# A change to a kernel

A Trainium2 kernel in Tile for eight cores. Each change is traced through the code before it is run; then its result is given, and at the end why.

## The inputs

From the reference program:

~~~python
kernel_name = 'mk_seq_postln_d2_jaxref_r8_f1b0a7'
~~~

The reference program's inputs, by name, type and shape, before any split over the cores:

~~~text
L0_attn_x: bfloat16 [8, 512, 128]
L0_attn_ln_w: bfloat16 [128]
L0_attn_ln_b: bfloat16 [128]
L0_attn_Wq: bfloat16 [128, 64]
L0_attn_Wk: bfloat16 [128, 64]
L0_attn_Wv: bfloat16 [128, 128]
L0_attn_gk_w1: bfloat16 [128, 16]
L0_attn_gk_w2: bfloat16 [16, 64]
L0_attn_gk_b2: bfloat16 [64]
L0_attn_Wg: bfloat16 [128, 128]
L0_attn_rms_w: bfloat16 [8]
L0_attn_Wo: bfloat16 [128, 128]
L0_attn_W1: bfloat16 [128, 256]
L0_attn_b1: bfloat16 [256]
L0_attn_W2: bfloat16 [256, 128]
L0_attn_b2: bfloat16 [128]
L0_ffn_router_w: bfloat16 [8, 128]
L0_ffn_experts_bias: bfloat16 [8]
L0_ffn_w1: bfloat16 [8, 128, 256]
L0_ffn_w3: bfloat16 [8, 128, 256]
L0_ffn_w2: bfloat16 [8, 256, 128]
L0_ffn_sw1: bfloat16 [1, 128, 256]
L0_ffn_sw3: bfloat16 [1, 128, 256]
L0_ffn_sw2: bfloat16 [1, 256, 128]
L1_attn_w_qkv: bfloat16 [384, 128]
L1_attn_w_fc: bfloat16 [128, 128]
L1_attn_b_fc: bfloat16 [128]
L1_attn_gamma: bfloat16 [128]
L1_attn_beta: bfloat16 [128]
L1_ffn_w1: bfloat16 [128, 512]
L1_ffn_b1: bfloat16 [512]
L1_ffn_w2: bfloat16 [512, 128]
L1_ffn_b2: bfloat16 [128]
~~~

## The kernel

This version passes the check below.

~~~python
import numpy as np
from contextlib import ExitStack
from concourse.kernels.custom_comms.operand import get_peer_info
from concourse.libnrt import ArmIdentity
from concourse import mybir
F32 = mybir.dt.float32
F16 = mybir.dt.float16
BF = mybir.dt.bfloat16
U32 = mybir.dt.uint32
I32 = mybir.dt.int32
A = mybir.AluOpType
AF = mybir.ActivationFunctionType
AX = mybir.AxisListType.X
EPS = 1e-5
VS = 1.0 / 16.0
def input_shard_spec():
    return {"L0_attn_x": (("core_a", "core_b", "hbm"), None, None)}
def kernel(tc, ins, outs):
    nc = tc.nc
    V, S, P, PE = nc.vector, nc.scalar, nc.gpsimd, nc.tensor
    out = outs[0]
    c16 = np.zeros((128, 648), np.float16)
    c16[:, :128] = np.eye(128)
    c16[:, 128:256] = 1.0
    c16[:, 256:264] = np.arange(8)
    c16[:, 264:392] = 0.5 * np.eye(128)
    c16[:, 392:520] = (np.eye(128) * 0x3F80).astype(np.uint16).view(np.float16)
    c16[:, 520:648] = np.eye(128) - 1.0 / 128
    sel = np.zeros((2, 64, 2, 4, 16, 8), np.float16)
    for a in range(2):
        for h in range(16):
            for k in range(4):
                sel[a, h * 4 + k, a, k, h, :] = 1.0
    c16_d = nc.inline_tensor(c16, name="c16_const")
    sel_d = nc.inline_tensor(np.concatenate([sel.reshape(128, 1024), np.full((128, 128), 1.0 / 128, np.float16)], 1), name="sel_const")
    with ExitStack() as outer, ExitStack() as es:
        ep = outer.enter_context(tc.sbuf_pool(name="exchange", bufs=1))
        mine = [ep.tile([128, 256], BF, name=f"mine{a}") for a in range(2)]
        every = [ep.tile([128, 8, 2, 128], BF, name=f"every{a}") for a in range(2)]
        es.enter_context(tc.block(schedule_with_timeline_sim=True))
        cp = es.enter_context(tc.sbuf_pool(name="const", bufs=1))
        wp = es.enter_context(tc.sbuf_pool(name="work", bufs=2))
        bk = [es.enter_context(tc.psum_pool(name=f"bank{i}", bufs=1)) for i in range(8)]
        G, U, M = (bk[0], bk[3]), (bk[1], bk[4]), (bk[2], bk[5])
        X = (bk[6], bk[7])
        def ct(shape, dt, name):
            return cp.tile(shape, dt, name=name)
        def ps(pool, name, shape=(128, 2, 256), dt=F32):
            return pool.tile(list(shape), dt, name=name, tag="t")
        def mm(o, l, r, start=False, stop=False):
            return PE.matmul(o, l, r, start=start, stop=stop, skip_group_check=True)
        x = ct([128, 2, 2, 128], BF, "x")
        xin = ins["L0_attn_x"][0].rearrange("(a p i) d -> p a i d", a=2, i=2)
        rows = ct([2, 128], BF, "rows")
        rows2 = ct([1, 128], BF, "rows2")
        b1r = ct([1, 256], BF, "b1r")
        fb1r = ct([128, 512], BF, "fb1r")
        sy, ac, po = nc.sync.dma_start, nc.scalar.dma_start, nc.gpsimd.dma_start
        c16t = ct([128, 648], F16, "c16t")
        def load(name, shape, src, eng=sy):
            t = ct(shape, BF, name)
            eng(out=t[:], in_=src)
            return t
        sy(out=x[:, 0], in_=xin[:, 0])
        ac(out=x[:, 1], in_=xin[:, 1])
        sy(out=c16t[:], in_=c16_d[:])
        ET = mybir.EngineType
        es.enter_context(tc.manual_schedule(engines={ET.DVE, ET.PE, ET.Activation, ET.Pool}))
        wz = ct([128, 256], F16, "wz")
        P.memset(wz[:], 0.0)
        w12 = ct([128, 256], F16, "w12")
        P.memset(w12[:], 0.0)
        c40 = ct([128, 1], F32, "c40")
        P.memset(c40[:], 40.0)
        mhalf = ct([128, 2], F32, "mhalf")
        P.memset(mhalf[:], -0.5)
        sall = ct([128, 28, 9], F32, "sall")
        P.memset(sall[:, :, 6:8], 0.0)
        P.memset(sall[:, :, 8:9], 128 * EPS)
        stt = [sall[:, n, :] for n in range(28)]
        sqs = [ct([128, 32, 9], F32, f"sq{a}") for a in range(2)]
        for t in sqs:
            P.memset(t[:, :, 8:9], 8 * EPS * (0.5 / VS) ** -2)
        gw1 = load("gw1", [128, 16], ins["L0_attn_gk_w1"][:, :], po)
        gw2 = load("gw2", [16, 64], ins["L0_attn_gk_w2"][:, :], po)
        sy(out=rows[0:1, :], in_=ins["L0_attn_ln_w"][None, :])
        ac(out=rows[1:2, :], in_=ins["L0_attn_ln_b"][None, :])
        gb2 = ct([1, 2, 64], BF, "gb2")
        sy(out=gb2[:], in_=ins["L0_attn_gk_b2"][None, None, :].to_broadcast([1, 2, 64]))
        wk = load("wk", [128, 64], ins["L0_attn_Wk"][:, :])
        wv = load("wv", [128, 128], ins["L0_attn_Wv"][:, :])
        wq = load("wq", [128, 64], ins["L0_attn_Wq"][:, :])
        selt = ct([128, 1152], F16, "selt")
        mean = selt[:, 1024:1152]
        sy(out=selt[:], in_=sel_d[:])
        sy(out=rows2[0:1, :].rearrange("p (a b) -> p a b", a=16),
           in_=ins["L0_attn_rms_w"][None, None, :].to_broadcast([1, 16, 8]))
        rw = load("rw", [8, 128], ins["L0_ffn_router_w"][:, :])
        wg = load("wg", [128, 128], ins["L0_attn_Wg"][:, :])
        wo = load("wo", [128, 128], ins["L0_attn_Wo"][:, :])
        sy(out=b1r[:], in_=ins["L0_attn_b1"][None, :])
        w1 = load("w1", [128, 256], ins["L0_attn_W1"][:, :])
        w2 = load("w2", [128, 2, 128], ins["L0_attn_W2"].rearrange("(j p) d -> p j d", p=128))
        b2 = load("b2", [1, 128], ins["L0_attn_b2"][None, :])
        eb = load("eb", [1, 8], ins["L0_ffn_experts_bias"][None, :])
        mw1 = ct([128, 9, 256], BF, "mw1")
        mw3 = ct([128, 9, 256], BF, "mw3")
        mw2 = ct([128, 9, 2, 128], BF, "mw2")
        sy(out=mw1[:, 8, :], in_=ins["L0_ffn_sw1"][0])
        sy(out=mw3[:, 8, :], in_=ins["L0_ffn_sw3"][0])
        sy(out=mw2[:, 8], in_=ins["L0_ffn_sw2"][0].rearrange("(j p) d -> p j d", p=128))
        for a in range(0, 8, 2):
            sy(out=mw1[:, a:a + 2, :], in_=ins["L0_ffn_w1"][a:a + 2].rearrange("e d h -> d e h"))
            sy(out=mw3[:, a:a + 2, :], in_=ins["L0_ffn_w3"][a:a + 2].rearrange("e d h -> d e h"))
            for e in (a, a + 1):
                sy(out=mw2[:, e], in_=ins["L0_ffn_w2"][e].rearrange("(j p) d -> p j d", p=128))
        wv1 = load("wv1", [128, 128], ins["L1_attn_w_qkv"][256:384, :])
        wfc = load("wfc", [128, 128], ins["L1_attn_w_fc"][:, :])
        bfc = load("bfc", [1, 128], ins["L1_attn_b_fc"][None, :])
        gam = load("gam", [128, 128], ins["L1_attn_gamma"][None, :].to_broadcast([128, 128]))
        bet = load("bet", [128, 128], ins["L1_attn_beta"][None, :].to_broadcast([128, 128]))
        fw1 = load("fw1", [128, 512], ins["L1_ffn_w1"][:, :])
        fw2 = load("fw2", [128, 4, 128], ins["L1_ffn_w2"].rearrange("(j p) d -> p j d", p=128))
        sy(out=fb1r[:], in_=ins["L1_ffn_b1"][None, :].to_broadcast([128, 512]))
        fb2 = load("fb2", [128, 128], ins["L1_ffn_b2"][None, :].to_broadcast([128, 128]))
        S.preload_act_table_set("natural_log_exp_and_others")
        ident, ones, iota8 = c16t[:, 0:128], c16t[:, 128:256], c16t[:, 256:264]
        half, identb = c16t[:, 264:392], c16t[:, 392:520].bitcast(BF)
        center = c16t[:, 520:648]
        act_table = S.preload_act_table
        def order_after(later, earlier):
            tc.add_manual_dep(later.ins, earlier.ins.name,
                              mybir.DependencyInfo(mybir.DependencyClass.NoSync, mybir.DependencyReason.DATA),
                              reason="activation table order")
        def ln_stats(srcs, nm, mid=None):
            mv = wp.tile([128, 2, 2], F32, name=nm + "mv", tag="mv", bufs=6)
            rs = wp.tile([128, 2], F32, name=nm + "rs", tag="rs", bufs=6)
            sts = [stt.pop() for _ in range(2)]
            for i in range(2):
                V.bn_stats(sts[i][:, 0:6], srcs[i])
            if mid:
                mid()
            for i in range(2):
                V.bn_aggr(mv[:, i, :], sts[i])
            P.tensor_tensor(rs[:], mv[:, :, 1], mhalf[:], A.pow)
            return mv, rs
        def ln_sqrt(srcs, nm, mid=None, gap=None):
            mv = wp.tile([128, 2, 2], F32, name=nm + "mv", tag="mv", bufs=6)
            rs = wp.tile([128, 2], F32, name=nm + "rs", tag="rs", bufs=6)
            sts = [stt.pop() for _ in range(2)]
            for i in range(2):
                V.bn_stats(sts[i][:, 0:6], srcs[i])
            if mid:
                mid()
            V.bn_aggr(mv[:, 0, :], sts[0])
            if gap:
                gap()
            V.bn_aggr(mv[:, 1, :], sts[1])
            S.activation(rs[:], mv[:, :, 1], AF.Sqrt)
            return mv, rs
        def ln_lnexp(srcs, nm):
            mv = wp.tile([128, 2, 2], F32, name=nm + "mv", tag="mv", bufs=6)
            rs = wp.tile([128, 2], F32, name=nm + "rs", tag="rs", bufs=6)
            sts = [stt.pop() for _ in range(2)]
            for i in range(2):
                V.bn_stats(sts[i][:, 0:6], srcs[i])
            for i in range(2):
                V.bn_aggr(mv[:, i, :], sts[i])
            inv_sqrt(rs[:], mv[:, :, 1])
            return mv, rs
        def inv_sqrt(dst, src):
            S.activation(dst, src, AF.Ln)
            S.activation(dst, dst, AF.Exp, scale=-0.5)
        def ln_rec(mr):
            V.reciprocal(mr[1][:], mr[1][:])
        def ln_apply(dst, srcs, mr):
            mv, rs = mr
            return [V.tensor_scalar(dst[i], srcs[i], mv[:, i, 0:1], rs[:, i:i + 1], A.subtract, A.mult)
                    for i in range(2)]
        def tp2(pool, src, nm):
            tp = ps(pool, nm, (128, 256), F16)
            for i in range(2):
                PE.transpose(tp[:, i * 128:(i + 1) * 128], src[:, i, :], ident)
            return tp
        def warm_pe(bank, n):
            t = ps(bank, "fill", (128, 256))
            for _ in range(n):
                mm(t[:], ident, mw1[:, 8, :], True, True)
        def flat(t):
            return t.rearrange("p i d -> p (i d)")
        late = {}
        xn, xT, hT, vts, avfs, hls = ([None, None] for _ in range(6))
        hs = [None, None]
        vec = ct([128, 2], F32, "vec")
        vec2 = ct([128, 1], F32, "vec2")
        wos = ct([128, 128], F16, "wos")
        w1s = ct([128, 256], F16, "w1s")
        lbh = ct([128, 1], F16, "lbh")
        r8 = float(np.sqrt(8.0))
        rwt = ct([128, 8], BF, "rwt")
        lw, lb = vec[:, 0:1], vec[:, 1:2]
        def fill(bank, n):
            t = ps(bank, "fill0", (128, 256))
            for _ in range(n):
                mm(t[:], wz[:, 0:128], wz[:], True, True)
        fill(M[1], 13)
        def apply1(a, i):
            V.tensor_scalar(hs[a][:, i, :], x[:, a, i, :], mr[a][0][:, i, 0:1], mr[a][1][:, i:i + 1], A.subtract, A.mult)
        def htp(a, i):
            mm(htps[a][:, i:256:2], hs[a][:, i, :], ident, True, True)
        htps = []
        for a in range(2):
            hs[a] = wp.tile([128, 2, 128], F16, name="h", tag="h")
            hT[a] = wp.tile([128, 256], F16, name="hT", tag="hT")
        mr = [ln_lnexp([x[:, 0, i, :] for i in range(2)], "l1")]
        g1p = ps(G[1], "g1p", (16, 128), BF)
        PE.transpose(g1p[:], gw1[:], identb[:])
        g1t = ct([16, 128], BF, "g1t")
        S.copy(g1t[:], g1p[:])
        fill(M[1], 1)
        mr.append(ln_lnexp([x[:, 1, i, :] for i in range(2)], "l1"))
        htps.append(ps(M[0], "hTp", (128, 256)))
        for i in range(2):
            apply1(0, i)
            htp(0, i)
        vp = ps(X[0], "vp", (128, 2), BF)
        PE.transpose(vp[:], rows[:], identb[0:2, 0:2])
        w12p = ps(U[1], "w12p", (128, 128))
        mm(w12p[:], g1t[:], gw2[:, None, :].to_broadcast([16, 2, 64]), True, True)
        S.copy(vec[:], vp[:])
        S.copy(lbh[:], vp[:, 1:2])
        S.copy(w12[:].rearrange("p (q c) -> p q c", q=4)[:, 0:4:3, :], w12p[:].rearrange("p (q c) -> p q c", q=2))
        S.activation(hT[0][:], htps[0][:], AF.Identity, bias=lb, scale=lw)
        fill(U[0], 2)
        htps.append(ps(M[1], "hTp", (128, 256)))
        for i in range(2):
            apply1(1, i)
            htp(1, i)
        V.tensor_scalar(hT[1][:], htps[1][:], lw, lb, A.mult, A.add)
        wke = ct([128, 4, 16, 8], BF, "wke")
        wqe = ct([128, 4, 16, 8], BF, "wqe")
        for w, we in ((wk, wke), (wq, wqe)):
            P.tensor_copy(we[:], w[:].rearrange("p (h k) -> p k h", k=4)[:, :, :, None].to_broadcast([128, 4, 16, 8]))
        P.tensor_tensor(w1s[:], w1[:], lw.to_broadcast([128, 256]), A.mult)
        za = ct([128, 256], F32, "za")
        nl = ct([128, 256], F16, "nl")
        vpp = [None, None]
        def vproj(a):
            vps = ps(M[a], "vps", (128, 256))
            mm(vps[:], wv[:], hT[a][:], True, True)
            vpp[a] = vps
        def v_evac(a):
            vps = vpp[a]
            vts[a] = wp.tile([128, 256], F16, name="vt", tag="vt")
            V.tensor_scalar(vts[a][:], vps[:], VS, None, A.mult)
        kps, kts, kvs, qps, qts, aps, ops = {}, {}, {}, {}, {}, {}, {}
        def qk_mm(dst, bank, nm, w, a, j):
            t = ps(bank, nm)
            for i in range(2):
                mm(t[:, i, :], w[:, 2 * j + i].rearrange("p a b -> p (a b)"), hT[a][:], True, True)
            dst[a, j] = t
        def kp_mm(a, j):
            qk_mm(kps, G[a], "kp", wke, a, j)
        def qp_mm(a, j, bank=None):
            qk_mm(qps, bank or M[a], "qp", wqe, a, j)
        def evac(dst, src, a, j, nm):
            t = wp.tile([128, 2, 256], F16, name=nm, tag=nm)
            S.copy(t[:], src[a, j][:])
            dst[a, j] = t
        def kv_mul(eng, src, a, j):
            kv = wp.tile([128, 2, 256], F16, name="kv", tag="kv", bufs=4)
            eng.tensor_tensor(kv[:], src[a, j][:], vts[a][:, None, :].to_broadcast([128, 2, 256]), A.mult)
            kvs[a, j] = kv
        def ap_mm(a, j, bank):
            ap = ps(bank, "ap")
            for i in range(2):
                k = 4 * a + 2 * j + i
                mm(ap[:, i, :], selt[:, k * 128:(k + 1) * 128], nl[:], True, True)
            aps[a, j] = ap
        def decay(a, j):
            dec = ct([128, 2, 256], F32, f"dec{a}{j}")
            S.activation(dec[:], aps[a, j][:], AF.Exp, scale=1.0 / 16.0)
            aps[a, j] = dec
        sts = [ct([128, 4, 256], F16, f"state{a}") for a in range(2)]
        pts = [ct([128, 4, 256], F16, f"pt{a}") for a in range(2)]
        def scan(a, j, i):
            k = 2 * j + i
            V.tensor_tensor_scan(sts[a][:, k, :], aps[a, j][:, i, :], kvs[a, j][:, i, :],
                                 0.0 if a == 0 else sts[0][:, k, 255:256], A.mult, A.add)
        def pt_mul(eng, a, j):
            eng.tensor_tensor(pts[a][:, 2 * j:2 * j + 2, :], qts[a, j][:], sts[a][:, 2 * j:2 * j + 2, :], A.mult)
        def op_mm(a):
            op = ps(U[a], "op", (128, 256))
            for i in range(2):
                for k in range(4):
                    mm(op[:, i * 128:(i + 1) * 128], pts[a][:, k, i:256:2], ident, k == 0, k == 3)
            ops[a] = op
        gu = ct([128, 2, 256], F32, "gu")
        gt = ct([128, 2, 256], F32, "gt")
        gsg = ct([128, 2, 256], F32, "gsg")
        def small_weights():
            vp2 = ps(X[1], "vp2", (128, 1), BF)
            PE.transpose(vp2[:], rows2[:], identb[0:1, 0:1])
            V.tensor_scalar(vec2[:], vp2[:], r8, None, A.mult)
            rwp = ps(X[0], "rwp", (128, 8), BF)
            PE.transpose(rwp[:], rw[:], identb[0:8, 0:8])
            V.tensor_copy(rwt[:], rwp[:])
        def gate_in():
            gp = ps(G[0], "gp")
            for b in range(2):
                for i in range(2):
                    mm(gp[:, b, i * 128:(i + 1) * 128], hT[b][:, i:256:2], wg[:], True, True)
            gps.append(gp)
        gps = []
        zp = ps(U[0], "zp", (128, 256))
        mm(zp[:], gb2[:].rearrange("p a b -> p (a b)"), ones[0:1, 0:1].to_broadcast([1, 256]), True)
        mm(zp[:], w12[:, 0:128], hT[0][:])
        vproj(0)
        kp_mm(0, 0)
        mm(zp[:], w12[:, 128:256], hT[1][:], False, True)
        S.activation(za[:], zp[:], AF.Abs)
        S.activation(za[:], za[:], AF.Exp, scale=-1.0)
        S.activation(za[:], za[:], AF.Ln, bias=1.0)
        v_evac(0)
        vproj(1)
        kv_mul(V, kps, 0, 0)
        kp_mm(1, 0)
        qp_mm(0, 0)
        v_evac(1)
        V.scalar_tensor_tensor(nl[:], zp[:], 0.0, za[:], A.min, A.subtract)
        kp_mm(0, 1)
        qp_mm(1, 0)
        small_weights()
        evac(qts, qps, 0, 0, "qt")
        kv_mul(V, kps, 0, 1)
        ap_mm(0, 0, U[1])
        ap_mm(0, 1, X[1])
        ap_mm(1, 0, U[0])
        decay(0, 0)
        kv_mul(V, kps, 1, 0)
        decay(0, 1)
        decay(1, 0)
        qp_mm(0, 1)
        gate_in()
        kp_mm(1, 1)
        ap_mm(1, 1, X[1])
        scan(0, 0, 0)
        P.tensor_tensor(wos[:], wo[:], vec2[:, 0:1].to_broadcast([128, 128]), A.mult)
        evac(kts, kps, 1, 1, "kt")
        fill(X[0], 6)
        scan(0, 0, 1)
        evac(qts, qps, 0, 1, "qt")
        pt_mul(P, 0, 0)
        S.activation(gu[:], gps[0][:], AF.Relu, bias=40.0)
        qp_mm(1, 1, M[0])
        fill(X[0], 2)
        scan(0, 1, 0)
        kv_mul(P, kts, 1, 1)
        scan(0, 1, 1)
        S.activation(gt[:], gu[:], AF.Exp, bias=40.0, scale=-1.0)
        P.tensor_scalar(gu[:, 1], gu[:, 1], -40.0, None, A.add)
        pt_mul(V, 0, 1)
        decay(1, 1)
        op_mm(0)
        scan(1, 0, 0)
        S.activation(gt[:], gt[:], AF.Ln, bias=1.0)
        scan(1, 0, 1)
        acc1 = [ps(X[0], "acc1", (128, 2, 128)), None]
        mm(flat(acc1[0][:]), ident, flat(x[:, 0]), True)
        fps1 = [None, None]
        def ffn_bias(a):
            fp = ps(G[a], "fp")
            for j in range(2):
                mm(fp[:, j, :], w1[:, j * 128:(j + 1) * 128], lbh[:, 0:1].to_broadcast([128, 256]), j == 0)
                mm(fp[:, j, :], b1r[:, j * 128:(j + 1) * 128], ones[0:1, 0:1].to_broadcast([1, 256]))
            fps1[a] = fp
        ogs, xrs, ys, ons = {}, {}, {}, {}
        def rms_sq(a):
            S.activation(sqs[a][:, :, 0:8], ops[a][:].rearrange("p (h v) -> p h v", v=8), AF.Square)
        def rms_og(a):
            og = wp.tile([128, 256], F32, name="og", tag="og")
            if a:
                V.tensor_tensor(og[:], gu[:, a, :], ops[a][:], A.mult)
            else:
                V.scalar_tensor_tensor(og[:], gu[:, a, :], -40.0, ops[a][:], A.add, A.mult)
                P.tensor_tensor(og[:], og[:], gsg[:, a, :], A.mult)
            ogs[a] = og
        def rms_sum(a):
            xr = wp.tile([128, 32], F32, name="xr", tag="xr")
            V.tensor_reduce(xr[:], sqs[a][:], AX, A.add)
            y = wp.tile([128, 32], F32, name="y", tag="y")
            inv_sqrt(y[:], xr[:])
            ys[a] = y
        def rms_on(a):
            y = ys[a]
            on = wp.tile([128, 2, 128], F16, name="on", tag="on")
            V.tensor_tensor(on[:].rearrange("p a (h v) -> p (a h) v", v=8), ogs[a][:].rearrange("p (h v) -> p h v", v=8),
                            y[:, :, None].to_broadcast([128, 32, 8]), A.mult)
            ons[a] = on
        def tp_copy(src, a, nm, eng):
            tp = tp2(M[a], src, nm + "p")
            t = wp.tile([128, 256], F16, name=nm, tag=nm)
            (S.copy if eng is S else eng.tensor_copy)(t[:], tp[:])
            return t
        def views(t):
            return [t[:, i, :] for i in range(2)]
        def attn_in(a):
            return tp_copy(ons[a], a, "onT", S)
        def attn_out(a, onT):
            for i in range(2):
                mm(acc1[a][:, i, :], onT[:, i * 128:(i + 1) * 128], wos[:], False, True)
        def ffn_in(a, m2, eng):
            h2 = wp.tile([128, 2, 128], F16, name="h2", tag="h2")
            ln_apply(views(h2), views(acc1[a]), m2)
            return tp_copy(h2, a, "h2T", eng)
        def ffn_mid(a, h2T):
            for j in range(2):
                mm(fps1[a][:, j, :], w1s[:, j * 128:(j + 1) * 128], h2T[:], False, True)
            ge = wp.tile([128, 2, 256], F16, name="ge", tag="ge")
            S.activation(ge[:], fps1[a][:], AF.Gelu)
            mm(flat(acc1[a][:]), ident, flat(x[:, a]))
            mm(flat(acc1[a][:]), ones[0:1, :], b2[:, None, :].to_broadcast([1, 2, 128]))
            return ge
        def ffn_out(a, ge):
            for j in range(2):
                for i in range(2):
                    mm(acc1[a][:, i, :], ge[:, j, i * 128:(i + 1) * 128], w2[:, j, :], False, j == 1)
        xn[:] = [wp.tile([128, 2, 128], F16, name="xn", tag="xn") for _ in range(2)]
        def xn_apply(a, m3, i):
            V.tensor_scalar(xn[a][:, i, :], acc1[a][:, i, :], m3[0][:, i, 0:1], m3[1][:, i:i + 1], A.subtract, A.mult)
        rms_sq(0)
        S.activation(gsg[:], gt[:], AF.Exp, scale=-1.0)
        evac(qts, qps, 1, 0, "qt1")
        rms_og(0)
        rms_sum(0)
        evac(qts, qps, 1, 1, "qt1")
        ffn_bias(1)
        ffn_bias(0)
        fill(U[0], 4)
        scan(1, 1, 0)
        pt_mul(P, 1, 0)
        P.tensor_tensor(gu[:, 1], gu[:, 1], gsg[:, 1], A.mult)
        rms_on(0)
        scan(1, 1, 1)
        pt_mul(V, 1, 1)
        onT0 = attn_in(0)
        attn_out(0, onT0)
        op_mm(1)
        acc1[1] = ps(X[1], "acc1", (128, 2, 128))
        mm(flat(acc1[1][:]), ident, flat(x[:, 1]), True)
        fill(U[0], 6)
        rms_sq(1)
        m2a = ln_lnexp(views(acc1[0]), "l2")
        rms_sum(1)
        rms_og(1)
        act_table(AF.Gelu)
        h2 = wp.tile([128, 2, 128], F16, name="h2", tag="h2")
        h2p = ps(M[0], "h2Tp", (128, 256), F16)
        def h2_part(i):
            V.tensor_scalar(h2[:, i, :], acc1[0][:, i, :], m2a[0][:, i, 0:1], m2a[1][:, i:i + 1], A.subtract, A.mult)
        def h2_tp(i):
            PE.transpose(h2p[:, i * 128:(i + 1) * 128], h2[:, i, :], ident)
        h2_part(0)
        h2_tp(0)
        rms_on(1)
        onTp1 = tp2(M[1], ons[1], "onTp")
        h2_part(1)
        h2_tp(1)
        wft = ct([128, 128], F16, "wft")
        mt = ct([128, 128], F16, "mt")
        mtg = ct([128, 128], F16, "mtg")
        bc = ct([1, 128], F16, "bc")
        bg = ct([1, 128], F16, "bg")
        bbar = ct([1, 1], F32, "bbar")
        onT1 = wp.tile([128, 256], F16, name="onT", tag="onT")
        V.tensor_copy(onT1[:], onTp1[:])
        attn_out(1, onT1)
        h2Ta = wp.tile([128, 256], F16, name="h2T", tag="h2T")
        V.tensor_copy(h2Ta[:], h2p[:])
        m2b = ln_stats(views(acc1[1]), "l2")
        gea = ffn_mid(0, h2Ta)
        wfp = ps(U[0], "wfp", (128, 128))
        mm(wfp[:], wfc[:], center, True, True)
        warm_pe(U[1], 2)
        S.copy(wft[:], wfp[:])
        ffn_out(0, gea)
        warm_pe(U[1], 4)
        h2Tb = ffn_in(1, m2b, S)
        mtp = ps(U[0], "mtp", (128, 128))
        mm(mtp[:], wv1[:], wft[:], True, True)
        warm_pe(U[1], 3)
        m3a = ln_stats(views(acc1[0]), "l3")
        geb = ffn_mid(1, h2Tb)
        warm_pe(U[1], 3)
        act_table(AF.Silu)
        for i in range(2):
            xn_apply(0, m3a, i)
        xTp0 = tp2(M[0], xn[0], "xTp")
        xT[0] = wp.tile([128, 256], F16, name="xT", tag="xT")
        V.tensor_copy(xT[0][:], xTp0[:])
        ffn_out(1, geb)
        acc2 = [None, None]
        cwb = [ct([128, 8, 256], F16, f"cwb{a}") for a in range(2)]
        sgs, hhs, xss, ups, rt = {}, {}, {}, {}, {}
        def chain(key, inst):
            if key in late:
                order_after(inst, late[key])
            late[key] = inst
        def logits(a):
            lg = ps(M[a], "lg", (128, 2, 8))
            mm(lg[:].rearrange("p a b -> p (a b)"), ones[0:1, :], eb[:, None, :].to_broadcast([1, 2, 8]), True)
            for i in range(2):
                mm(lg[:, i, :], xT[a][:, i * 128:(i + 1) * 128], rwt[:], False, True)
            rt[a] = lg
        def acc2_init(a):
            acc2[a] = ps(X[a], "acc2", (128, 2, 128))
            mm(flat(acc2[a][:]), ident, flat(xn[a][:]), True)
        def route_top(a):
            top = wp.tile([128, 2, 8], F32, name="top", tag="top")
            for i in range(2):
                V.max(top[:, i, :], rt[a][:, i, :])
            rt[a] = (rt[a], top)
        def route1(a):
            lg, top = rt[a]
            idx = wp.tile([128, 2, 8], U32, name="idx", tag="idx")
            df = wp.tile([128, 2, 1], F32, name="df", tag="df")
            V.tensor_tensor(df[:], top[:, :, 1:2], top[:, :, 0:1], A.subtract)
            th = wp.tile([128, 2, 1], F32, name="th", tag="th")
            S.activation(th[:], df[:], AF.Tanh, scale=0.5)
            for i in range(2):
                V.max_index(idx[:, i, :], top[:, i, :], lg[:, i, :])
            e12 = wp.tile([128, 2, 2, 8], F32, name="e12", tag="e12")
            for i in range(2):
                V.tensor_tensor(e12[:, i], iota8[:, None, :].to_broadcast([128, 2, 8]), idx[:, i, 0:2, None].to_broadcast([128, 2, 8]), A.is_equal)
            dd = wp.tile([128, 2, 8], F32, name="dd", tag="dd")
            V.tensor_tensor(dd[:], e12[:, :, 1, :], e12[:, :, 0, :], A.subtract)
            sm = wp.tile([128, 2, 8], F32, name="sm", tag="sm")
            V.tensor_tensor(sm[:], e12[:, :, 0, :], e12[:, :, 1, :], A.add)
            cw16 = wp.tile([128, 2, 8], F16, name="cw16", tag="cw16")
            for i in range(2):
                V.scalar_tensor_tensor(cw16[:, i, :], dd[:, i, :], th[:, i, :], sm[:, i, :], A.mult, A.add)
            rt[a] = cw16
        def route2(a):
            cp8 = ps(M[a], "cp8", (8, 256))
            for i in range(2):
                mm(cp8[:, i * 128:(i + 1) * 128], rt[a][:, i, :], half, True, True)
            rt[a] = cp8
        def route3(a):
            cwT = wp.tile([8, 256], F16, name="cwT", tag="cwT")
            V.tensor_copy(cwT[:], rt[a][:])
            rt[a] = cwT
            for e in range(2 - 2 * a, 8):
                chain("cwb", sy(out=cwb[a][:, e, :], in_=cwT[e:e + 1, None, :].to_broadcast([1, 128, 256])))
        gbanks = [G[0], U[1], G[1]]
        def gate(a, e):
            bank = gbanks.pop(0)
            gbanks.append(bank)
            gp = ps(bank, "mg")
            for j in range(2):
                mm(gp[:, j, :], mw1[:, e, j * 128:(j + 1) * 128], xT[a][:], True, True)
            sg = ct([128, 2, 256], F16, f"sg{a}{e}")
            S.activation(sg[:], gp[:], AF.Silu)
            sgs[a, e] = sg
        def scale_x(a, e, eng):
            xs = ct([128, 256], F16, f"xs{a}{e}")
            eng.tensor_tensor(xs[:], xT[a][:], cwb[a][:, e, :], A.mult)
            xss[a, e] = xs
        def up(a, e, bank):
            t = ps(bank, "mu")
            src = xT[a] if e == 8 else xss[a, e]
            for j in range(2):
                mm(t[:, j, :], mw3[:, e, j * 128:(j + 1) * 128], src[:], True, True)
            ups[a, e] = t
        def hid(a, e, mode=0):
            t, sg = ups[a, e], sgs[a, e]
            hh = wp.tile([128, 2, 256], F16, name="hh", tag="hh", bufs=5)
            if mode == 2:
                ut = wp.tile([128, 256], F16, name="ut2", tag="ut2")
                S.copy(ut[:], t[:, 1, :])
                V.tensor_tensor(hh[:, 0, :], t[:, 0, :], sg[:, 0, :], A.mult)
                V.tensor_tensor(hh[:, 1, :], ut[:], sg[:, 1, :], A.mult)
            elif mode == 1:
                ut = wp.tile([128, 2, 256], F16, name="ut", tag="ut", bufs=3)
                S.copy(ut[:], t[:])
                V.tensor_tensor(hh[:], ut[:], sg[:], A.mult)
            else:
                V.tensor_tensor(hh[:], t[:], sg[:], A.mult)
            hhs[a, e] = hh
        def down(a, e):
            hh = hhs[a, e]
            for j in range(2):
                for i in range(2):
                    mm(acc2[a][:, i, :], hh[:, j, i * 128:(i + 1) * 128], mw2[:, e, j, :], False, e == 7 and j == 1)
        x2 = [wp.tile([128, 2, 128], F16, name="x2", tag="x2") for _ in range(2)]
        x2b = [wp.tile([128, 2, 128], F16, name="x2b", tag="x2b") for _ in range(2)]
        x2g = [wp.tile([128, 2, 128], F16, name="x2g", tag="x2g") for _ in range(2)]
        S.copy(mt[:], mtp[:])
        logits(0)
        gate(0, 8)
        acc2_init(0)
        m3b = ln_stats(views(acc1[1]), "l3", lambda: route_top(0))
        route1(0)
        up(0, 8, U[0])
        gate(0, 0)
        gate(0, 1)
        gate(0, 2)
        xn_apply(1, m3b, 0)
        route2(0)
        route3(0)
        P.tensor_tensor(mtg[:], mt[:], gam[:], A.mult)
        for e in range(2, 8):
            scale_x(0, e, P)
        gate(0, 3)
        xn_apply(1, m3b, 1)
        cwp = ps(M[0], "cwp")
        for e in range(2):
            mm(cwp[:, e, :], ident[0:8, e:e + 1].to_broadcast([8, 128]), rt[0][:], True, True)
        xs2 = ct([128, 2, 256], F16, "xs2")
        V.tensor_tensor(xs2[:], xT[0][:, None, :].to_broadcast([128, 2, 256]), cwp[:], A.mult)
        for e in range(2):
            xss[0, e] = xs2[:, e, :]
        gate(0, 4)
        xTp1 = tp2(M[1], xn[1], "xTp")
        gate(0, 5)
        xT[1] = wp.tile([128, 256], F16, name="xT", tag="xT")
        V.tensor_copy(xT[1][:], xTp1[:])
        hid(0, 8)
        up(0, 0, M[0])
        gate(0, 6)
        logits(1)
        acc2_init(1)
        hid(0, 0)
        up(0, 1, U[0])
        route_top(1)
        route1(1)
        gate(0, 7)
        down(0, 8)
        hid(0, 1, 1)
        gate(1, 8)
        up(0, 2, M[0])
        route2(1)
        down(0, 0)
        route3(1)
        for e in range(8):
            scale_x(1, e, P)
        hid(0, 2, 1)
        gate(1, 0)
        up(0, 3, U[0])
        hid(0, 3)
        down(0, 1)
        gate(1, 1)
        up(0, 4, M[1])
        hid(0, 4)
        down(0, 2)
        gate(1, 2)
        gate(1, 3)
        up(0, 5, M[0])
        V.tensor_reduce(bbar[:], bfc[:], AX, A.add)
        hid(0, 5)
        down(0, 3)
        gate(1, 4)
        up(0, 6, U[0])
        V.tensor_scalar(bbar[:], bbar[:], 1.0 / 128, None, A.mult)
        hid(0, 6)
        down(0, 4)
        gate(1, 5)
        gate(1, 6)
        up(0, 7, M[1])
        V.tensor_scalar(bc[:], bfc[:], bbar[:, 0:1], None, A.subtract)
        P.tensor_tensor(bg[:], bc[:], gam[0:1, :], A.mult)
        hid(0, 7)
        down(0, 5)
        gate(1, 7)
        m4 = [None, None]
        def x2_apply(a):
            ln_apply(views(x2[a]), views(acc2[a]), m4[a])
        def x2_pool(dst, a, w, op):
            P.tensor_tensor(dst[a][:], x2[a][:], w[:, None, :].to_broadcast([128, 2, 128]), op)
        m4mv = wp.tile([128, 2, 2], F32, name="l4mv", tag="mv", bufs=6)
        m4rs = wp.tile([128, 2], F32, name="l4rs", tag="rs", bufs=6)
        m4st = [stt.pop() for _ in range(2)]
        m4[0] = (m4mv, m4rs)
        ub = [M[0], U[0], M[1]] + gbanks
        pend = [(0, 6), (0, 7)]
        for n, e in enumerate((8, 0, 1, 2, 3, 4, 5, 6, 7)):
            up(1, e, ub[n % 6])
            if n in (4, 5):
                V.bn_stats(m4st[n - 4][:, 0:6], acc2[0][:, n - 4, :])
            elif n in (6, 7):
                V.bn_aggr(m4mv[:, n - 6, :], m4st[n - 6])
            hid(1, e, 2 if e == 7 else 1)
            pend.append((1, e))
            if len(pend) > 3:
                down(*pend.pop(0))
        P.tensor_tensor(m4rs[:], m4mv[:, :, 1], mhalf[:], A.pow)
        act_table(AF.Sqrt)
        for u in pend:
            down(*u)
        x2_apply(0)
        x2_pool(x2g, 0, gam, A.mult)
        m4[1] = ln_sqrt(views(acc2[1]), "l4")
        x2_pool(x2b, 0, bet, A.add)
        ln_rec(m4[1])
        sbp = ps(G[0], "sbp", (128, 128))
        acc3 = [ps(X[0], "acc3", (128, 2, 128)), None]
        accg = [ps(M[0], "accg", (128, 2, 128)), None]
        for i in range(2):
            mm(sbp[:], x2[0][:, i, :], ones, i == 0)
        def acc_init(a):
            if a:
                acc3[a] = ps(X[a], "acc3", (128, 2, 128))
                accg[a] = ps(M[a], "accg", (128, 2, 128))
            mm(flat(acc3[a][:]), ident, flat(x2[a][:]), True)
            mm(flat(acc3[a][:]), ones[0:1, :], bc[:, None, :].to_broadcast([1, 2, 128]))
        def accg_init(a):
            mm(flat(accg[a][:]), ident, flat(x2g[a][:]), True)
            mm(flat(accg[a][:]), ones[0:1, :], bg[:, None, :].to_broadcast([1, 2, 128]))
        def attn_add(acc, w):
            for i in range(2):
                mm(acc[:, i, :], sb[:], w[:], False, True)
        acc_init(0)
        accg_init(0)
        warm_pe(U[1], 5)
        x2_apply(1)
        for i in range(2):
            mm(sbp[:], x2[1][:, i, :], ones, False, i == 1)
        sb = ct([128, 128], F16, "sb")
        S.copy(sb[:], sbp[:])
        x2_pool(x2g, 1, gam, A.mult)
        x2_pool(x2b, 1, bet, A.add)
        acc_init(1)
        for a in range(2):
            attn_add(acc3[a], mt)
        attn_add(accg[0], mtg)
        fpss = [[None, None], [None, None]]
        def ffn2_bias(a, jj):
            fp = ps((G, U)[jj][a], "fp2")
            for i in range(2):
                j = 2 * jj + i
                mm(fp[:, i, :], fb1r[:, j * 128:(j + 1) * 128], mean[:, 0:1].to_broadcast([128, 256]), i == 0)
            fpss[a][jj] = fp
        accg_init(1)
        attn_add(accg[1], mtg)
        warm_pe(U[1], 12)
        for a in range(2):
            for jj in range(2):
                ffn2_bias(a, jj)
        oview = out.rearrange("(h l) (a p i) d -> a p h l (i d)", h=2, a=2, i=2)
        h6 = [wp.tile([128, 2, 128], F16, name="h6", tag="h6") for _ in range(2)]
        x3s = [wp.tile([128, 2, 128], F16, name="x3", tag="x3") for _ in range(2)]
        acc4 = [None, None]
        x3Ts, ges = [None, None], [None, None]
        def h6_make(a, rs, mid=None):
            for i in range(2):
                if i and mid:
                    mid()
                V.scalar_tensor_tensor(h6[a][:, i, :], accg[a][:, i, :], rs[:, i:i + 1], x2b[a][:, i, :], A.mult, A.add)
        def acc4_bias(a):
            acc4[a] = ps(X[a], "acc4", (128, 2, 128))
            mm(acc4[a][:], mean, fb2[:, None, :].to_broadcast([128, 2, 128]), True)
        def x3_make(a, m6):
            ln_apply(views(x3s[a]), views(h6[a]), m6)
        def ffn2_in(a, jj):
            for j in (2 * jj, 2 * jj + 1):
                mm(fpss[a][jj][:, j % 2, :], fw1[:, j * 128:(j + 1) * 128], x3Ts[a][:], False, True)
        def gelu2(a, jj):
            if jj == 0:
                ges[a] = wp.tile([128, 4, 256], F16, name="ge2", tag="ge2")
            S.activation(ges[a][:, 2 * jj:2 * jj + 2, :], fpss[a][jj][:], AF.Gelu)
        def ffn2_out(a, jj):
            for j in (2 * jj, 2 * jj + 1):
                for i in range(2):
                    mm(acc4[a][:, i, :], ges[a][:, j, i * 128:(i + 1) * 128], fw2[:, j, :], False, j == 3)
        def finish(a, i, m7):
            mv, rs = m7
            part = mine[a][:, i * 128:(i + 1) * 128]
            V.tensor_scalar(part, acc4[a][:, i, :], mv[:, i, 0:1], rs[:, i:i + 1], A.subtract, A.mult)
        def gather(cc):
            place = {ident_k.logical: ident_k.pa for ident_k in (ArmIdentity(k, n=128) for k in range(128))}
            for arm in tc.SwitchCoreId([mybir.EngineType.Pool, mybir.EngineType.SP, mybir.EngineType.Activation], n=128):
                rank = arm.logical % 8
                base = arm.logical - rank
                to = place[base]
                peer = get_peer_info(arm.pa, to)
                for a in range(2):
                    for i in range(2):
                        cc.remote_dma(every[a][:, rank, i, :], mine[a][:, i * 128:(i + 1) * 128], remote_sem=cc.sems[4 * a + rank % 4],
                                      pid=peer.peer_pid, routing_id=peer.peer_routing_id, dma_engine_mask=peer.peer_dma_mask)
                if rank == 0:
                    for a in range(2):
                        for g in range(4):
                            total = sum(2 * get_peer_info(place[base + r], to).peer_dma_mask.bit_count()
                                        for r in range(8) if r % 4 == g)
                            part = every[a][:].rearrange("p (h l) i d -> p h l (i d)", h=2)[:, :, g]
                            cc.wait_inc(cc.sems[4 * a + g], total, acquire=[part])
                            (nc.sync, nc.scalar)[g % 2].dma_start(out=oview[a][:, :, g], in_=part)
        cc = outer.enter_context(tc.collective(replica_groups=[list(range(8))], shared_outs=[every[0][:], every[1][:]], sems=8))
        m5a = ln_sqrt(views(acc3[0]), "l5")
        def h6_first():
            ln_rec(m5a)
            h6_make(0, m5a[1])
        m5b = ln_sqrt(views(acc3[1]), "l5", h6_first)
        m6a = ln_sqrt(views(h6[0]), "l6", None, lambda: ln_rec(m5b))
        act_table(AF.Gelu)
        h6_make(1, m5b[1], lambda: ln_rec(m6a))
        acc4_bias(0)
        acc4_bias(1)
        x3_make(0, m6a)
        x3Ts[0] = tp_copy(x3s[0], 0, "x3T", S)
        m6b = ln_stats(views(h6[1]), "l6")
        ffn2_in(0, 0)
        gelu2(0, 0)
        ffn2_in(0, 1)
        gelu2(0, 1)
        mm(flat(acc4[0][:]), ident, flat(x3s[0][:]))
        x3_make(1, m6b)
        x3Ts[1] = tp_copy(x3s[1], 1, "x3T", V)
        ffn2_out(0, 0)
        ffn2_out(0, 1)
        ffn2_in(1, 0)
        gelu2(1, 0)
        ffn2_in(1, 1)
        gelu2(1, 1)
        m7a = ln_stats(views(acc4[0]), "l7")
        mm(flat(acc4[1][:]), ident, flat(x3s[1][:]))
        ffn2_out(1, 0)
        ffn2_out(1, 1)
        act_table(AF.Sqrt)
        finish(0, 0, m7a)
        finish(0, 1, m7a)
        m7b = ln_sqrt(views(acc4[1]), "l7")
        ln_rec(m7b)
        for i in range(2):
            finish(1, i, m7b)
        es.close()
        gather(cc)
~~~

## The check

Each version is built for the chip and then run in the instruction-level simulator with its race detector on. The run must end, and the outputs must be finite and agree with the reference within bounds. A version can fail by a data race, a semaphore race, a deadlock, NaN or inf, wrong values, a read of memory that it has not written, or a refusal by the build. The simulator fills memory that was never written with NaN and refuses most reads of bytes that still belong to an earlier tile. Tile gives a tile its slot at its first write; tiles of one tag take their slots in the order in which the code first writes them, while other ready work may be reordered; a deadlock over slots is found when the kernel is built.

## Change 1, to the kernel above

~~~diff
--- before.py
+++ after.py
@@ -488,9 +488,13 @@
         h2Tb = ffn_in(1, m2b, S)
         mtp = ps(U[0], "mtp", (128, 128))
         mm(mtp[:], wv1[:], wft[:], True, True)
+        mt0 = ct([128, 128], F16, "mt0")
+        S.copy(mt0[:], mtp[:])
         warm_pe(U[1], 3)
         m3a = ln_stats(views(acc1[0]), "l3")
         geb = ffn_mid(1, h2Tb)
+        mtp = ps(U[0], "mtp", (128, 128))
+        mm(mtp[:], center, mt0[:], True, True)
         warm_pe(U[1], 3)
         act_table(AF.Silu)
         for i in range(2):
@@ -696,10 +700,17 @@
         act_table(AF.Sqrt)
         for u in pend:
             down(*u)
-        x2_apply(0)
+        raw = wp.tile([128, 2, 128], F16, name="raw", tag="raw")
+        rs16 = wp.tile([128, 2], F16, name="rs16", tag="rs16")
+        S.copy(raw[:], acc2[1][:])
+        def x2_one(a, i):
+            V.tensor_scalar(x2[a][:, i, :], acc2[a][:, i, :], m4[a][0][:, i, 0:1], m4[a][1][:, i:i + 1], A.subtract, A.mult)
+        x2_one(0, 0)
+        m4[1] = ln_sqrt(views(acc2[1]), "l4")
+        x2_one(0, 1)
         x2_pool(x2g, 0, gam, A.mult)
-        m4[1] = ln_sqrt(views(acc2[1]), "l4")
         x2_pool(x2b, 0, bet, A.add)
+        V.reciprocal(rs16[:], m4[1][1][:])
         ln_rec(m4[1])
         sbp = ps(G[0], "sbp", (128, 128))
         acc3 = [ps(X[0], "acc3", (128, 2, 128)), None]
@@ -719,19 +730,18 @@
             for i in range(2):
                 mm(acc[:, i, :], sb[:], w[:], False, True)
         acc_init(0)
+        for i in range(2):
+            mm(sbp[:], raw[:, i, :], rs16[:, i:i + 1].to_broadcast([128, 128]), False, i == 1)
         accg_init(0)
-        warm_pe(U[1], 5)
         x2_apply(1)
-        for i in range(2):
-            mm(sbp[:], x2[1][:, i, :], ones, False, i == 1)
         sb = ct([128, 128], F16, "sb")
         S.copy(sb[:], sbp[:])
+        attn_add(acc3[0], mt)
+        attn_add(accg[0], mtg)
         x2_pool(x2g, 1, gam, A.mult)
         x2_pool(x2b, 1, bet, A.add)
         acc_init(1)
-        for a in range(2):
-            attn_add(acc3[a], mt)
-        attn_add(accg[0], mtg)
+        attn_add(acc3[1], mt)
         fpss = [[None, None], [None, None]]
         def ffn2_bias(a, jj):
             fp = ps((G, U)[jj][a], "fp2")
~~~

### Trace

1. The diff, in order.
 - Hunk 1a adds `mt0` (const pool, [128,128] F16, 256 bytes per partition) and `S.copy(mt0[:], mtp[:])`, which reads bank U[0] (bk[1]).
 - Hunk 1b adds a second tile `mtp` in U[0], tag "t", and `mm(mtp[:], center, mt0[:], True, True)`.
 - Hunk 2 adds `raw` (work pool, [128,2,128] F16, two slots) and `rs16` ([128,2] F16). `S.copy` reads `acc2[1]` in X[1] (bk[7]). `x2_apply(0)` is split into two `x2_one` calls around an earlier `ln_sqrt` for `m4[1]`. `V.reciprocal(rs16, ...)` is added.
 - Hunk 3 builds the second half of `sbp` (G[0], bk[0]) from `raw` and `rs16`, drops `warm_pe(U[1], 5)`, and moves `attn_add(acc3[0], mt)` and `attn_add(accg[0], mtg)` ahead of the a=1 pool work.

2. U[0] slot order. The tiles of tag "t" in bk[1] are now first written as `wfp`, `mtp`, second `mtp`, then the "mu" tile of `up(0, 8, U[0])`. The first `mtp` is read only by the `mt0` copy, which precedes the second `ps(U[0], "mtp", ...)` in program order. The single slot is therefore released by an instruction that waits on nothing later. The name `mtp` is rebound, so `S.copy(mt[:], mtp[:])` reads the second tile, and that read precedes `up(0, 8, U[0])`.

3. Engine order around hunk 1. Scalar runs the `h2T` copy of `ffn_in`, the `mt0` copy, then the Gelu of `ffn_mid(1, h2Tb)`. TensorE runs the first `mtp` matmul, three warm matmuls into U[1], the matmuls of `ffn_mid`, then the second `mtp` matmul. The `mt0` copy needs only the first `mtp` matmul, and the second matmul needs only the copy. The dependencies all point forward, so there is no cycle. A copy is in every activation set, as the Trainium skill's ScalarE page states, so Gelu's table does not matter to it.

4. What does the second matmul compute? A matmul gives `lhsT.T @ rhs`. `center` is `np.eye(128) - 1.0 / 128`, symmetric and exact in F16 (127/128 and -1/128). The new `mt` is therefore C times the old `mt`, with C acting on the input feature index. `attn_add` computes `sb.T @ mt`, which becomes (C·sb).T @ old mt. `mtg` is made from `mt` by a column scale and carries the same C.

5. Does that suit both halves of `sbp`? For a=0, `x2[0]` rows are normalised, so their feature mean is zero up to rounding and C leaves them alone. For a=1 the new term is the sum over tokens of rs_t · acc2_t, without the mean subtracted. The omitted part is the sum of rs_t · mu_t, a vector constant over features, and C sends a constant vector to zero. The two forms agree algebraically.

6. Operand layout of the new term. `raw[:, i, :]` is [token 128, feature 128] as stationary operand. `rs16[:, i:i + 1].to_broadcast([128, 128])` is [token, 128 columns], with step 0 along the free dimension and dim 0 still the partitions. The result is [feature, column], equal in every column, the same shape as `x2[0][:, i, :]` against `ones`. Both operands are F16 in SBUF, and `rs16` elements start at multiples of 2 bytes, which the skill's SBUF page requires.

7. Is the right quantity in `rs16`? `ln_sqrt` leaves `rs` = sqrt(var + eps). `V.reciprocal(rs16[:], m4[1][1][:])` comes before `ln_rec(m4[1])`, so it takes one reciprocal of the standard deviation. `ln_rec` then overwrites `rs` in place for `x2_apply(1)`; Tile tracks that write after read. If the two lines stood the other way, `rs16` would hold the deviation itself; they do not. The reciprocal is elementwise into SBUF, with no accumulation into a narrow type.

8. Precision. F16 rounding of rs is at most about 5e-4 relative, and `raw` rounds to the same relative size, comparable with the F16 rounding that `x2[1]` had. Over 256 tokens independent roundings grow as a root, to some thousandths beside a sum of many units. `sb` now also carries a common offset before C; with residual means small, F16 range and step are not threatened. The extra F16 rounding in `mt0` is of the same order as the one in `mt`. No factor is lost.

9. `acc2[1]` in X[1]. Its last writer is `down(1, 7)` from `for u in pend`, which precedes `S.copy(raw[:], acc2[1][:])`. VectorE's `bn_stats` reads the same bank soon afterwards. Could Scalar and Vector collide there? The PSUM page makes even two reads of one bank and quadrant a collision, but Tile serialises two engines on one bank within a tensor. The bank's next tile, `acc3[1]`, is first written in `acc_init(1)`, after `x2_apply(1)`, so both readers come first.

10. The split of `x2_apply(0)`. `x2_one(0, 0)` and `x2_one(0, 1)` use `m4[0]`, set before the loop, with the same operands as `ln_apply`. Assigning `m4[1]` between them does not touch index 0. Both halves are written before `x2_pool(x2g, 0, gam, A.mult)` and before the `sbp` matmuls. `stt.pop()` order and the "mv" and "rs" tile order stay the same: `m4[0]` first, then `m4[1]`.

11. The `sbp` group in G[0]. The first matmul has `i == 0` as start; three accumulating ones follow, the last with stop. Between them `acc_init(0)` writes X[0], and no start falls in bk[0]. `accg_init(0)` goes to M[0] after the group. The bits of bk[0] therefore survive until the last addition.

12. Cross-engine order. Vector: `x2_one(0, 0)`, two `bn_stats`, two `bn_aggr`, `x2_one(0, 1)`, two reciprocals, `x2_apply(1)`. Scalar: `raw` copy, Sqrt, `sb` copy. TensorE: `x2[0]` sums, `acc_init(0)`, `raw` sums, `accg_init(0)`, two `attn_add`, `acc_init(1)`. Pool: pow, `x2g[0]`, `x2b[0]`, `x2g[1]`, `x2b[1]`. Sqrt waits for `bn_aggr`; the reciprocal waits for Sqrt; the `raw` sums wait for the reciprocal; `sb` waits for those sums. `accg_init(0)` waits for Pool's `x2g[0]`, which waits only for `x2_one(0, 1)`. Every edge leads forward.

13. Moved `attn_add` calls. `sb` is allocated and copied just before them, `acc_init(0)` and `accg_init(0)` have opened both groups, and `mt` and `mtg` are long written. `attn_add(acc3[1], mt)` follows `acc_init(1)`. Each accumulator still gets exactly one `attn_add`; `accg[1]` keeps its unchanged line.

14. The removed `warm_pe(U[1], 5)` wrote a tile nobody reads; the later `warm_pe(U[1], 12)` allocates its own. SBUF grows by under 2 KiB per partition.

15. Weighing. No step leaves a fault. The riskiest new access is the `raw` and `rs16` product standing in for `x2[1]`; the `center` matmul into the rebound `mtp` closes it, with `V.reciprocal(rs16...)` ahead of `ln_rec`. A small doubt stays over the numeric margin and over a builder objection to the F16 reciprocal. The forecast is a pass.

Verdict before the run: it passes the check (chance of passing: 88 in 100).

### Result

The version was refused by the build.

~~~text
ValueError: Not accumulating in float32! This might be a precision bug. Fix or silence `with nc.allow_low_precision(reason=...):`
~~~

## Trying a fix

The message refuses an instruction whose result is narrower than float32, and carries no line number. The likely source is `V.reciprocal(rs16[:], m4[1][1][:])`, added by the change: `rs16` is F16, while every other `reciprocal` runs inside `ln_rec` and writes an F32 `rs`. Step 7 of the trace took its elementwise nature for enough, and step 15 kept only a doubt. The other new F16 writes are `S.copy` and `tensor_scalar` results, forms the passing kernel already builds, and the matmuls write F32 PSUM. The change gives `raw` 1/deviation in F16 as its partner. The repair therefore lets `ln_rec(m4[1])` take the reciprocal in F32 and then narrows it by `V.tensor_copy`, a plain cast. No second F16 reciprocal is printed.

~~~diff
--- before.py
+++ after.py
@@ -711,6 +711,6 @@
         x2_pool(x2g, 0, gam, A.mult)
         x2_pool(x2b, 0, bet, A.add)
-        V.reciprocal(rs16[:], m4[1][1][:])
         ln_rec(m4[1])
+        V.tensor_copy(rs16[:], m4[1][1][:])
         sbp = ps(G[0], "sbp", (128, 128))
         acc3 = [ps(X[0], "acc3", (128, 2, 128)), None]
~~~

The only F16 reciprocal is gone, and `tensor_copy` with an F16 result already builds elsewhere. `rs16` reads the F32 reciprocal after `ln_rec` writes it, an order that Tile tracks, and `x2_apply(1)` reads the same values. No tile or byte is added. What remains is a fault the refusal may have hidden: the numeric margin of `raw` with its mean left in, or the rebound `mtp`. Both look sound, so a pass is likely. Chance of passing: 90 in 100.

The patched version passed the check.

The pass confirms that the F16 reciprocal was what the build refused, and that the numeric margin and the rebound `mtp` hold in the simulator; it was not run on a chip. The patch cures the fault for the check and keeps the change whole. The `raw` sums now wait for two Vector instructions, `ln_rec(m4[1])` and the cast, where the refused version had them wait for one reciprocal; the total number of Vector instructions is unchanged.

## Why change 1 failed

The rule comes from the builder's message and from the runs: a Vector reciprocal is held to a float32 result although it sums nothing, while a plain cast to F16 is accepted. Before the change, `V.reciprocal(mr[1][:], mr[1][:])` rewrote an F32 tile in place, so the rule was never met.

On a chip. The build refuses this version, so no program exists and nothing reaches a chip.

The trace in hindsight. Step 7 went wrong. It had the right line and closed it with "The reciprocal is elementwise into SBUF, with no accumulation into a narrow type", assuming that the builder looks only at reductions. The passing kernel's reciprocals all write F32, so the first one with an F16 output was the new form to flag. That other instructions may write F16, as `V.tensor_scalar` does into `x2`, did not clear this one. Step 15 raised "a builder objection to the F16 reciprocal" and set it aside as a small doubt.

Step 4 holds: `center` is symmetric, so (C·sb).T @ old mt follows. The patched version's pass supports the conclusions of steps 5, 8 and 12 in the simulator, with one of the two reciprocals in the Vector order of step 12 replaced by a cast.

To carry over. When a change makes a Vector reciprocal write a tile narrower than float32, such as F16, outside `nc.allow_low_precision`, expect the builder to refuse it as low-precision accumulation even though the operation is elementwise; look for a reciprocal in F32 followed by a cast.
